# A change to a kernel

A Trainium2 kernel in Tile for eight cores. Each change is traced through the code before it is run; then its result is given, and at the end why.

## The inputs

From the reference program:

~~~python
kernel_name = 'mk_cond_seq_d1_seqx_r2_b22e02'
~~~

The reference program's inputs, by name, type and shape, before any split over the cores:

~~~text
x: bfloat16 [2, 2048, 576]
cond_1152: bfloat16 [2, 576]
L0_cond_W_qkv: bfloat16 [576, 1728]
L0_cond_b_qkv: bfloat16 [1728]
L0_cond_W_proj: bfloat16 [576, 576]
L0_cond_b_proj: bfloat16 [576]
L0_cond_W_fc1: bfloat16 [576, 2304]
L0_cond_b_fc1: bfloat16 [2304]
L0_cond_W_fc2: bfloat16 [2304, 576]
L0_cond_b_fc2: bfloat16 [576]
L0_cond_W_ada: bfloat16 [576, 3456]
L0_cond_b_ada: bfloat16 [3456]
~~~

## The kernel

This version passes the check below.

~~~python
import concourse.bass as bass
import concourse.tile as tile
from concourse import mybir
from concourse.masks import make_identity
from contextlib import ExitStack
BF = mybir.dt.bfloat16
F32 = mybir.dt.float32
ACT = mybir.ActivationFunctionType
ALU = mybir.AluOpType
B, L, C, H, D, FF = 2, 2048, 576, 16, 36, 2304
GROUPS = [list(range(8))]
KT = [(k * 128, min(128, C - k * 128)) for k in range(5)]
NS = 0.513
R = 64
EPS = 1e-6
def input_shard_spec():
    return {
        "x": (("core_a",), None, None),
        "cond_1152": (("core_a",), None),
    }
def kernel(tc, ins, outs):
    with ExitStack() as es:
        es.enter_context(tc.manual_schedule(engines={mybir.EngineType.PE, mybir.EngineType.Pool}))
        _body(tc, es, ins, outs)
class Misc:
    SWITCH = 218.0
    def __init__(self):
        self.tasks = []
        self.done = set()
        self.now = 0.0
        self.open = None
    def add(self, gen, tag=None, chain=None, cost=0.0, front=False):
        t = {"g": gen, "tag": tag, "chain": chain, "ready": 0.0, "cost": cost}
        if front:
            self.tasks.insert(front - 1, t)
        else:
            self.tasks.append(t)
    def left(self):
        return sum(max(0.0, t["cost"]) for t in self.tasks)
    def _pick(self, force):
        if self.open is not None:
            return self.open
        seen = set()
        best = None
        for t in self.tasks:
            if t["chain"] not in seen or t["chain"] is None:
                if t["ready"] <= self.now:
                    return t
                if best is None or t["ready"] < best["ready"]:
                    best = t
            seen.add(t["chain"])
        if force and best is not None:
            self.now = max(self.now, best["ready"])
            return best
        return None
    def step(self, force=False):
        t = self._pick(force)
        if t is None:
            return None
        try:
            v = next(t["g"])
        except StopIteration:
            self.tasks.remove(t)
            if t["tag"]:
                self.done.add(t["tag"])
            self.open = None
            return 0.0
        if isinstance(v, tuple):
            t["ready"] = self.now + v[1]
            self.open = None
            return 0.0
        self.open = t
        t["cost"] -= v
        self.now += v
        return v
    def run(self, budget):
        spent = 0.0
        while spent < budget:
            v = self.step()
            if v is None:
                break
            spent += v
        if spent:
            self.now += self.SWITCH
        return spent
    def need(self, tag):
        while tag not in self.done:
            assert self.step(force=True) is not None
    def seg(self, tag, n=1):
        t = next((t for t in self.tasks if t["tag"] == tag), None)
        while t is not None and n:
            v = next(t["g"], None)
            if v is None:
                self.tasks.remove(t)
                self.done.add(tag)
                return
            if isinstance(v, tuple):
                n -= 1
    def drain(self):
        while self.tasks:
            self.step(force=True)
def _body(tc, es, ins, outs):
    nc = tc.nc
    ec = es.enter_context
    x, cond, out = ins["x"], ins["cond_1152"], outs[0]
    w_qkv, b_qkv = ins["L0_cond_W_qkv"], ins["L0_cond_b_qkv"]
    w_proj, b_proj = ins["L0_cond_W_proj"], ins["L0_cond_b_proj"]
    w_fc1, b_fc1 = ins["L0_cond_W_fc1"], ins["L0_cond_b_fc1"]
    w_fc2, b_fc2 = ins["L0_cond_W_fc2"], ins["L0_cond_b_fc2"]
    w_ada, b_ada = ins["L0_cond_W_ada"], ins["L0_cond_b_ada"]
    cp = ec(tc.sbuf_pool(name="const", bufs=1))
    wk = ec(tc.sbuf_pool(name="work", bufs=2))
    ovA = ec(tc.sbuf_pool(name="ovA", bufs=1))
    ovB = ec(tc.sbuf_pool(name="ovB", bufs=1))
    ovX = ec(tc.sbuf_pool(name="ovX", bufs=1))
    psS = ec(tc.psum_pool(name="psS", bufs=2))
    psA = ec(tc.psum_pool(name="psA", bufs=1))
    psM = ec(tc.psum_pool(name="psM", bufs=2))
    def kn_aug(k):
        return 128 if k < 4 else 65
    def load_ktiled(dst, w, b, c0, c1, eng):
        eng.dma_start(out=dst[:, 0:4, :], in_=w[0:512, c0:c1].rearrange("(k p) c -> p k c", p=128))
        eng.dma_start(out=dst[0:64, 4, :], in_=w[512:576, c0:c1])
        eng.dma_start(out=dst[64:65, 4, :], in_=b[c0:c1].rearrange("(o c) -> o c", o=1))
    ET = mybir.EngineType
    start = ExitStack()
    start.enter_context(tc.manual_schedule(engines={ET.PE, ET.Pool, ET.DVE, ET.Activation, ET.SP}))
    ident = cp.tile([128, 128], BF, name="ident")
    make_identity(nc, ident[:])
    crow = cp.tile([1, C], BF, name="crow")
    nc.sync.dma_start(out=crow[:], in_=cond[:, :])
    wadaA = ovA.tile([128, 5, 2, C], BF, name="wadaA", offset=0)
    wadaB = ovB.tile([128, 5, 4, C], BF, name="wadaB", offset=0)
    def ada_w(kn, k, sec, c0, c1):
        return wadaA[0:kn, k, sec, c0:c1] if sec < 2 else wadaB[0:kn, k, sec - 2, c0:c1]
    xT = [cp.tile([128, 5, 512], BF, name=f"xT{rc}") for rc in range(4)]
    xr = [ovX.tile([128, 4, C], BF, name=f"xr{rc}", offset=4608 * rc) for rc in range(4)]
    def load_xr(rc, eng):
        eng.dma_start(out=xr[rc][:], in_=x[0, rc * 512:(rc + 1) * 512, :].rearrange("(t p) c -> p t c", p=128))
    def load_xT(rc, eng):
        rows = slice(rc * 512, (rc + 1) * 512)
        eng.dma_start_transpose(xT[rc][:, 0:4, :], x[0, rows, 0:512])
        eng.dma_start_transpose(xT[rc][:, 4:5, :], x[0, rows, 448:576])
    nc.sync.dma_start(out=xr[0][:, 0:2, :], in_=x[0, 0:256, :].rearrange("(t p) c -> p t c", p=128))
    wA = wadaA[:].rearrange("p k s c -> p k (s c)")
    nc.scalar.dma_start(out=wA[64:65, 4, :], in_=b_ada[0:1152].rearrange("(o c) -> o c", o=1))
    nc.scalar.dma_start(out=wA[0:64, 4, :], in_=w_ada[512:576, 0:1152])
    nc.scalar.dma_start(out=wA[:, 0:4, :], in_=w_ada[0:512, 0:1152].rearrange("(k p) c -> p k c", p=128))
    pid_s = nc.sync.partition_id()
    hg_s = nc.sync.snap(pid_s % 4)
    wraw = ovA.tile([128, 5, 3, 144], BF, name="wraw", offset=11520)
    braw = cp.tile([1, 3, 144], BF, name="braw")
    for s in range(3):
        c0 = hg_s * 144 + s * C
        nc.sync.dma_start(out=wraw[:, 0:4, s, :], in_=w_qkv[0:512, bass.ds(c0, 144)].rearrange("(k p) c -> p k c", p=128))
    nc.sync.dma_start(out=wraw[64:128, 4, :, :], in_=w_qkv[512:576, :].rearrange("p (s c) -> p s c", s=3)[:, :, bass.ds(hg_s * 144, 144)])
    nc.sync.dma_start(out=braw[:], in_=b_qkv[:].rearrange("(o s c) -> o s c", o=1, s=3)[:, :, bass.ds(hg_s * 144, 144)])
    pid_p = nc.gpsimd.partition_id()
    hg_p = nc.gpsimd.snap(pid_p % 4)
    zero = cp.tile([128, 512], BF, name="zero")
    nc.gpsimd.memset(zero[:], 0.0)
    onec = cp.tile([128, 1], BF, name="onec")
    nc.vector.memset(onec[:], 1.0)
    ones = cp.tile([1, 128], BF, name="ones")
    nc.vector.memset(ones[:], 1.0)
    twos = cp.tile([1, 64], BF, name="twos")
    nc.vector.memset(twos[:], 2.0)
    nhalf = cp.tile([128, 4], F32, name="nhalf")
    nc.vector.memset(nhalf[:], -0.5)
    wq = cp.tile([128, 5, 432], BF, name="wq")
    nc.vector.memset(wq[0:64, 4, :], 0.0)
    lcs = cp.tile([128, 4], BF, name="lcs")
    nc.vector.memset(lcs[:], -1.0)
    nc.vector.memset(lcs[:, 3:4], 0.0)
    lsh = cp.tile([128, 5, 4], BF, name="lsh")
    nc.vector.memset(lsh[:], 0.0)
    e3 = cp.tile([1, 4], BF, name="e3")
    nc.vector.memset(e3[:], 0.0)
    nc.vector.memset(e3[:, 3:4], 1.0)
    stg = [cp.tile([128, 8, 64], BF, name=f"stg{i}") for i in range(4)]
    for t in stg:
        nc.vector.memset(t[:, :, 36:64], 0.0)
        nc.vector.memset(t[:, 4:8, 36:37], 1.0)
    def pm():
        return psM.tile([128, 512], F32, name="pm", tag="pm")
    pc = pm()
    for k, (k0, kn) in enumerate(KT):
        nc.tensor.matmul(pc[0:kn, k:k + 1], crow[0:1, k0:k0 + kn], ones[0:1, 0:1], start=(k == 0), stop=True, skip_group_check=True)
    ccol = cp.tile([128, 5], F32, name="ccol")
    nc.vector.memset(ccol[:], 0.0)
    nc.vector.tensor_copy(ccol[:, 0:4], pc[:, 0:4])
    nc.vector.tensor_copy(ccol[0:64, 4:5], pc[0:64, 4:5])
    sg = cp.tile([128, 5], F32, name="sg")
    nc.scalar.activation(sg[:], ccol[:], ACT.Tanh, scale=0.5)
    for h in range(2):
        if h:
            nc.sync.dma_start(out=xr[0][:, 2:4, :], in_=x[0, 256:512, :].rearrange("(t p) c -> p t c", p=128))
        hs = slice(256 * h, 256 * h + 256)
        nc.sync.dma_start_transpose(xT[0][:, 0:4, hs], x[0, hs, 0:512])
        nc.sync.dma_start_transpose(xT[0][:, 4:5, hs], x[0, hs, 448:576])
    for rc in range(1, 4):
        load_xr(rc, nc.sync)
        load_xT(rc, nc.sync)
    nc.vector.tensor_scalar(sg[:], sg[:], 0.5, 0.5, ALU.mult, ALU.add)
    scol = cp.tile([128, 5], BF, name="scol")
    nc.vector.tensor_mul(scol[:], sg[:], ccol[:])
    nc.vector.memset(scol[64:65, 4:5], 1.0)
    nm2 = cp.tile([4, 1], F32, name="nm2")
    nc.vector.tensor_scalar(nm2[:], ident[0:4, 2:3], -1.0, None, ALU.mult)
    sbc = cp.tile([128, 5, 128], BF, name="sbc")
    v = cp.tile([128, 16, 4, 64], BF, name="v")
    nc.vector.memset(v[:, :, :, 36:64], 0.0)
    nc.vector.memset(v[:, :, :, 36:37], 1.0)
    def ada_cols(sec, tiles):
        pa = pm()
        for i, (j, o0, j0, jn) in enumerate(tiles):
            for k in range(5):
                nc.tensor.matmul(pa[o0:o0 + jn, j:j + 1], ada_w(kn_aug(k), k, sec, j0, j0 + jn), scol[0:kn_aug(k), k:k + 1],
                                 start=(i == 0 and k == 0), stop=(k == 4), skip_group_check=True)
        return pa
    MSA = [(k, 0, 128 * k, 128) for k in range(4)] + [(4, 64, 512, 64)]
    MLP = [(2 * b + h, 0, 288 * h + 128 * b, 128) for b in range(2) for h in range(2)] + [(4, 32 * h, 288 * h + 256, 32) for h in range(2)]
    aug = {}
    rsr = cp.tile([128, 16], F32, name="rsr")
    stt = {}
    def warm(n, late=False):
        pw = psA.tile([128, 512], F32, name="acc0") if late else psS.tile([128, 2, 512], F32, name="s")[:, 0, :]
        for _ in range(n):
            nc.tensor.matmul(pw[:, :], ident[:], zero[:], start=True, stop=True)
    mvs = {}
    junk = cp.tile([128, C], BF, name="junk")
    def mv_of(rc):
        if rc not in mvs:
            mvs[rc] = wk.tile([128, 4, 2], F32, name="mv1")
        return mvs[rc]
    def stats(rc, i0, i1):
        if rc not in stt:
            stt[rc] = wk.tile([128, 4, 12], F32, name="st1")
        for i in range(i0, i1):
            nc.vector.bn_stats(stt[rc][:, i, 0:6], xr[rc][:, i, 0:288])
            nc.vector.bn_stats(stt[rc][:, i, 6:12], xr[rc][:, i, 288:576])
    def aggr(rc, i0, i1):
        mv = mv_of(rc)
        for i in range(i0, i1):
            nc.vector.bn_aggr(mv[:, i, :], stt[rc][:, i, :])
    def stats_act(rc, i):
        mv = mv_of(rc)
        sm = wk.tile([128, 3], F32, name="sm")
        nc.scalar.activation(junk[:], xr[rc][:, i, :], ACT.Copy, accum_out=sm[:, 0:1])
        nc.scalar.activation(sm[:, 1:2], sm[:, 0:1], ACT.Copy, scale=-1.0 / C)
        nc.scalar.activation(mv[:, i, 0:1], sm[:, 0:1], ACT.Copy, scale=1.0 / C)
        nc.scalar.activation(junk[:], xr[rc][:, i, :], ACT.Square, bias=sm[:, 1:2], accum_out=sm[:, 2:3])
        nc.scalar.activation(mv[:, i, 1:2], sm[:, 2:3], ACT.Copy, scale=1.0 / C)
    ves = {}
    def stats_rs(rc, i0, i1):
        n = i1 - i0
        mv = mv_of(rc)
        ve = wk.tile([128, 4], F32, name="ve1")
        ves[rc] = ve
        nc.vector.tensor_scalar_add(ve[:, i0:i1], mv[:, i0:i1, 1], EPS)
        nc.gpsimd.tensor_tensor(rsr[:, 4 * rc + i0:4 * rc + i1], ve[:, i0:i1], nhalf[:, 0:n], ALU.pow)
        if (rc, i0) != (0, 2):
            aug[rc] = wk.tile([128, 4, 4], BF, name="aug")
        a = aug[rc]
        m = mv[:, i0:i1, 0:1]
        nc.vector.tensor_copy(a[:, i0:i1, 0:1], m)
        nc.vector.tensor_copy(a[:, i0:i1, 2:3], m)
        nc.vector.tensor_sub(a[:, i0:i1, 1:2], m, a[:, i0:i1, 0:1])
    def stats_std(rc, i0, i1):
        rs = rsr[:, 4 * rc + i0:4 * rc + i1]
        nc.vector.tensor_mul(aug[rc][:, i0:i1, 3:4], ves[rc][:, i0:i1].rearrange("p (a b) -> p a b", b=1), rs.rearrange("p (a b) -> p a b", b=1))
    def aug_rows(rc, i0, i1, e):
        pt = psM.tile([4, 4, 128], BF, name="pm", tag="pm")
        for i in range(i0, i1):
            nc.tensor.transpose(pt[:, i, :], aug[rc][:, i, :], ident[:])
        d = xT[rc][0:4, 4, 128 * i0:128 * i1], pt[:, i0:i1, :].rearrange("p a b -> p (a b)")
        if e == "a":
            nc.scalar.copy(*d)
        else:
            nc.vector.tensor_copy(*d)
    stats(0, 0, 2)
    aggr(0, 0, 2)
    stats_rs(0, 0, 2)
    stats_std(0, 0, 2)
    sc1 = cp.tile([128, 5], F32, name="sc1")
    warm(12)
    pa = ada_cols(1, MSA)
    nc.vector.tensor_scalar_add(sc1[:, 0:4], pa[:, 0:4], 1.0)
    nc.vector.tensor_scalar_add(sc1[64:128, 4:5], pa[64:128, 4:5], 1.0)
    pa = ada_cols(0, MSA)
    KR = [slice(0, 128)] * 4 + [slice(64, 128)]
    for k in (1, 3):
        nc.scalar.activation(wq[KR[k], k, :], wraw[KR[k], k, :, :].rearrange("p s c -> p (s c)"), ACT.Copy, scale=sc1[KR[k], k:k + 1])
    for k in (0, 2, 4):
        nc.vector.tensor_scalar(wq[KR[k], k, :], wraw[KR[k], k, :, :].rearrange("p s c -> p (s c)"), sc1[KR[k], k:k + 1], None, ALU.mult)
        if k == 0:
            nc.vector.tensor_copy(lsh[:, 0:4, 3], pa[:, 0:4])
            nc.vector.tensor_copy(lsh[64:128, 4, 3:4], pa[64:128, 4:5])
    warm(4)
    aug_rows(0, 0, 2, "a")
    pb = pm()
    nc.tensor.matmul(pb[0:4, 0:432], e3[:], braw[:].rearrange("p s c -> p (s c)"), start=True, stop=False)
    for k in range(5):
        nc.tensor.matmul(pb[0:4, 0:432], lsh[KR[k], k, :], wraw[KR[k], k, :, :].rearrange("p s c -> p (s c)"), start=False, stop=False)
    for i, k in enumerate((0, 1, 2, 3, 4)):
        nc.tensor.matmul(pb[0:4, 0:432], lcs[KR[k], :], wq[KR[k], k, :], start=False, stop=(i == 4))
    hi = cp.tile([4, 432], BF, name="hi")
    nc.vector.tensor_copy(hi[:], pb[0:4, 0:432])
    nc.vector.scalar_tensor_tensor(wq[0:4, 4, :], hi[:], nm2[:, 0:1], pb[0:4, 0:432], ALU.mult, ALU.add)
    load_ktiled(wadaB[:].rearrange("p k s c -> p k (s c)"), w_ada, b_ada, 1152, 3456, nc.sync)
    xown = cp.tile([128, 8, 288], BF, name="xown")
    wproj = cp.tile([128, 5, C], BF, name="wproj")
    load_ktiled(wproj, w_proj, b_proj, 0, C, nc.sync)
    w1 = cp.tile([128, 5, FF], BF, name="w1")
    for hf in range(2):
        nc.sync.dma_start(out=w1[:, hf:4:2, :], in_=w_fc1[288 * hf:288 * hf + 256, :].rearrange("(k p) c -> p k c", p=128))
        nc.sync.dma_start(out=w1[32 * hf:32 * hf + 32, 4, :], in_=w_fc1[288 * hf + 256:288 * hf + 288, :])
    nc.sync.dma_start(out=w1[64:65, 4, :], in_=b_fc1[:].rearrange("(o c) -> o c", o=1))
    w2 = cp.tile([128, 18, C], BF, name="w2")
    nc.sync.dma_start(out=w2[:], in_=w_fc2[:, :].rearrange("(k p) c -> p k c", p=128))
    b2 = cp.tile([1, C], BF, name="b2")
    nc.sync.dma_start(out=b2[:], in_=b_fc2[:].rearrange("(o c) -> o c", o=1))
    pid_v = nc.vector.partition_id()
    b2_v = nc.vector.snap((pid_v // 4) * 2)
    b4_v = nc.vector.snap((pid_v // 4) * 4)
    ot = [cp.tile([R, 640], BF, name=f"ot{i}") for i in range(2)]
    h2s = [cp.tile([128, 5, R], BF, name=f"h2{i}") for i in range(2)]
    flag = cp.tile([1, 1], mybir.dt.int32, name="flag")
    fl = cp.tile([128, 16], BF, name="fl")
    fla = cp.tile([128, 8, 16], BF, name="fla")
    qk = cp.tile([128, 4, L], BF, name="qk")
    def proj_mm(t, dst, c0, c1, k0, k1):
        rc, i = t // 4, t % 4
        for k in range(k0, k1):
            nc.tensor.matmul(dst, xT[rc][:, k, i * 128:(i + 1) * 128], wq[:, k, c0:c1], start=(k == 0), stop=(k == 4), skip_group_check=True)
    def heads(ap):
        return ap.rearrange("p (h d) -> p h d", d=36)
    def put_qk(t, ps, h0, h1):
        nc.vector.tensor_scalar(stg[t % 4][:, h0:h1, 0:36], heads(ps), rsr[:, t:t + 1], None, ALU.mult)
    def put_v(t, ps, e):
        if e == "a":
            nc.scalar.activation(v[:, t, :, 0:36], heads(ps), ACT.Copy, scale=rsr[:, t:t + 1])
        else:
            nc.vector.tensor_scalar(v[:, t, :, 0:36], heads(ps), rsr[:, t:t + 1], None, ALU.mult)
    def cols(ts, m0, m1):
        n = len(ts)
        ps = psM.tile([128, m1 - m0, n, 128], BF, name="pm", tag="pm")
        for i, t in enumerate(ts):
            for m in range(m0, m1):
                nc.tensor.transpose(ps[:, m - m0, i, :], stg[t % 4][:, 2 * m:2 * m + 2, :].rearrange("p a d -> p (a d)"), ident[:])
        nc.vector.tensor_copy(qk[:, m0:m1, ts[0] * 128:(ts[0] + n) * 128], ps[:].rearrange("p m i c -> p m (i c)"))
    def att_s(s, kt):
        st = psS.tile([128, 2, 2, 256], F32, name="s")
        for p in range(2):
            for a in range(2):
                for t in range(2):
                    k0 = kt * 128 + 64 * t
                    nc.tensor.matmul(st[64 * t:64 * t + 64, a, p, :], qk[64 * a:64 * a + 64, 2 + p, k0:k0 + 64], qk[64 * a:64 * a + 64, p, s * 256:(s + 1) * 256],
                                     start=(p == 0), stop=True, skip_group_check=True)
        pr = wk.tile([128, 2, 2, 256], BF, name="pr", bufs=5)
        nc.scalar.activation(pr[:], st[:], ACT.Exp, scale=1.0 / 6.0)
        return pr
    def att_v(pr, kt, acc):
        for p in range(2):
            for a in range(2):
                for t in range(2):
                    nc.tensor.matmul(acc[t][64 * a:64 * a + 64, p, :], v[64 * t:64 * t + 64, kt, 2 * p + a, :], pr[64 * t:64 * t + 64, a, p, :],
                                     start=(kt == 0 and p == 0), stop=(kt == 15), skip_group_check=True)
    def att_sum(acc):
        o = wk.tile([128, 2, 256], F32, name="o", bufs=1)
        nc.vector.tensor_copy(o[:], acc[0][:])
        ob = wk.tile([128, 2, 256], BF, name="ob")
        nc.vector.tensor_add(ob[:], o[:], acc[1][:])
        return ob
    send = [ovX.tile([R, 8, 144], BF, name=f"send{i}", offset=2304 * i) for i in range(2)]
    recv = [ovX.tile([R, 8, 144], BF, name=f"recv{i}", offset=4608 + 2304 * i) for i in range(2)]
    rall = cp.tile([128, 8, 8], F32, name="rall")
    def att_end(s, ob):
        sd = send[s % 2]
        if isinstance(ob, list):
            pt = psM.tile([128, 2, 2, 128], F32, name="pm", tag="pm")
            for i, o in enumerate(ob):
                for p in range(2):
                    for j in range(2):
                        nc.tensor.matmul(pt[:, j, p, :], o[:, p, 128 * j:128 * j + 128], ident[:], start=(i == p == j == 0), stop=(i == 1), skip_group_check=True)
        else:
            pt = psM.tile([128, 2, 2, 128], BF, name="pm", tag="pm")
            for p in range(2):
                for j in range(2):
                    nc.tensor.transpose(pt[:, j, p, :], ob[:, p, 128 * j:128 * j + 128], ident[:])
        pv = pt[:].rearrange("q j p (a d) -> q (j p a) d", d=64)
        r = rall[:, s, :].rearrange("q (h o) -> q h o", o=1)
        nc.vector.reciprocal(r, pv[:, :, 36:37])
        for hh in range(2):
            hs = slice(64 * hh, 64 * hh + 64)
            so = sd[:].rearrange("q (j o) c -> q j o c", o=2)[:, bass.ds(b2_v, 2), hh, :].rearrange("q j (h d) -> q j h d", d=36)
            nc.vector.tensor_tensor(so, pv[hs, :, 0:36].rearrange("q (j h) d -> q j h d", j=2),
                                    r[hs].rearrange("q (j h) o -> q j h o", j=2).to_broadcast([R, 2, 4, 36]), ALU.mult)
    def exchange(s):
        sd, rv = send[s % 2], recv[s % 2]
        with tc.collective(replica_groups=GROUPS, shared_outs=[rv[:]], sems=1) as cc:
            (sem,) = cc.sems
            inc = cc.remote_dma_broadcast_einops(rv[:], sd[:], remote_sem=sem, rearrange="R p S c -> S p R c")
            cc.wait_inc(sem, inc, acquire=[rv[:]])
    g1 = cp.tile([128, C], BF, name="g1")
    g2 = cp.tile([128, 288], F32, name="g2")
    sh2 = cp.tile([128, 5], F32, name="sh2")
    sc2 = cp.tile([128, 5], F32, name="sc2")
    def late_weights():
        nc.vector.tensor_copy(sbc[:], scol[:].rearrange("p (k o) -> p k o", o=1).to_broadcast([128, 5, 128]))
        for hf in range(2):
            cs = slice(hf * 288, (hf + 1) * 288)
            pg = pm()
            for k in range(5):
                kn = kn_aug(k)
                nc.tensor.matmul(pg[:, 0:288], sbc[0:kn, k, :], ada_w(kn, k, 2, cs.start, cs.stop), start=(k == 0), stop=(k == 4))
            nc.vector.tensor_copy(g1[:, cs], pg[:, 0:288])
            yield 5 * 288 * NS
        for sec, dst, one in ((4, sc2, 1.0), (3, sh2, 0.0)):
            pa = ada_cols(sec, MLP)
            nc.vector.tensor_scalar_add(dst[:, 0:4], pa[:, 0:4], one)
            nc.vector.tensor_scalar_add(dst[0:64, 4:5], pa[0:64, 4:5], one)
            yield 1400
        pg = pm()
        for k in range(5):
            kn = kn_aug(k)
            for hf in range(2):
                nc.tensor.matmul(pg[64 * hf:64 * hf + 64, 0:288], sbc[0:kn, k, 0:64], ada_w(kn, k, 5, 288 * hf, 288 * hf + 288),
                                 start=(k == 0), stop=(k == 4), skip_group_check=True)
        nc.vector.tensor_copy(g2[:], pg[:, 0:288])
        yield 5 * 288 * NS
        for k in range(5):
            kn = kn_aug(k)
            nc.vector.tensor_mul(wproj[0:kn, k, :], wproj[0:kn, k, :], g1[0:kn, :])
            yield 1.0
    state = {"tail": False}
    MLP_COST = 7400.0
    def mlp(c, tail):
        q0 = 256 * c
        yield ("gap", 2200.0 if tail else 6500.0)
        o_ = ot[c % 2]
        nc.vector.tensor_copy(o_[:, 0:576].rearrange("p (r c) -> p r c", c=144), recv[c % 2][:, bass.ds(b4_v, 4), :])
        pt = psM.tile([128, 5, R], BF, name="pm", tag="pm")
        for k in range(5):
            nc.tensor.transpose(pt[:, k, :], o_[:, k * 128:(k + 1) * 128], ident[0:R, 0:R])
        oT = wk.tile([128, 5, R], BF, name="oT")
        nc.vector.tensor_copy(oT[:], pt[:])
        x1 = ovA.tile([128, 288], F32, name=f"x1{c % 2}", offset=9216 + 1152 * (c % 2))
        st = wk.tile([128, 12], F32, name="st2")
        yield 200.0
        yield ("gap", 900.0)
        pp = pm()
        for k in range(5):
            kn = kn_aug(k)
            for hf in range(2):
                nc.tensor.matmul(pp[64 * hf:64 * hf + 64, 0:288], oT[0:kn, k, :], wproj[0:kn, k, 288 * hf:288 * hf + 288],
                                 start=(k == 0), stop=(k == 4), skip_group_check=True)
        nc.vector.tensor_add(x1[:], pp[:, 0:288], xown[:, c, :])
        nc.vector.bn_stats(st[:, 0:6], x1[:])
        nc.vector.tensor_copy(st[0:64, 6:12], st[64:128, 0:6])
        nc.vector.tensor_copy(st[64:128, 6:12], st[0:64, 0:6])
        mv = wk.tile([128, 2], F32, name="mv2")
        nc.vector.bn_aggr(mv[:], st[:])
        ve = wk.tile([128, 1], F32, name="ve2")
        nc.vector.tensor_scalar_add(ve[:], mv[:, 1:2], EPS)
        rs = wk.tile([128, 1], F32, name="rs2")
        nc.gpsimd.tensor_tensor(rs[:], ve[:], nhalf[:, 0:1], ALU.pow)
        xm = wk.tile([128, 288], BF, name="xm")
        nc.vector.tensor_scalar(xm[:], x1[:], mv[:, 0:1], rs[:, 0:1], ALU.subtract, ALU.mult)
        yield 5 * 288 * NS
        yield ("gap", 2600.0)
        pt = psM.tile([128, 3, 128], BF, name="pm", tag="pm")
        h2 = h2s[c % 2]
        for b in range(3):
            n = 32 if b == 2 else 128
            nc.tensor.transpose(pt[0:n, b, :], xm[:, 128 * b:128 * b + n], ident[:])
        for k in range(6):
            o0 = 32 if k == 5 else 0
            n = 128 if k < 4 else 32
            src = pt[0:n, k // 2, 64 * (k % 2):64 * (k % 2) + 64]
            j = min(k, 4)
            a = h2[o0:o0 + n, j, :], src, sc2[o0:o0 + n, j:j + 1], sh2[o0:o0 + n, j:j + 1]
            nc.vector.tensor_scalar(*a, ALU.mult, ALU.add)
        g = ovA.tile([128, 18, R], BF, name=f"g{c % 2}", offset=4608 * (c % 2))
        yield 200.0
        yield ("gap", 1100.0)
        tl = state["tail"]
        for f0, n in ((0, 6), (6, 6), (12, 6)):
            w = n * R
            pf = psS.tile([128, 2, 512], F32, name="s")[:, 0, :] if tl and f0 == 6 else pm()
            for i in range(n):
                for k in range(5):
                    kn = kn_aug(k)
                    nc.tensor.matmul(pf[:, i * R:(i + 1) * R], w1[0:kn, k, (f0 + i) * 128:(f0 + i + 1) * 128], h2[0:kn, k, :],
                                     start=(k == 0 and i == 0), stop=(k == 4), skip_group_check=True)
                if i % 2 and i < n - 1:
                    yield 350.0
            gd = g[:, f0:f0 + n, :].rearrange("p a b -> p (a b)")
            xb = wk.tile([128, 384], BF, name="xb")
            if tl:
                nc.scalar.activation(gd, pf[:, 0:w], ACT.Gelu_apprx_tanh)
            else:
                nc.vector.tensor_copy(xb[:], pf[:, 0:w])
                t = wk.tile([128, 384], BF, name="t")
                nc.vector.tensor_mul(t[:], xb[:], xb[:])
                nc.vector.tensor_scalar(t[:], t[:], 0.7978845608 * 0.044715, 0.7978845608, ALU.mult, ALU.add)
                nc.vector.tensor_mul(t[:], t[:], xb[:])
                th = wk.tile([128, 384], BF, name="th")
                nc.scalar.activation(th[:], t[:], ACT.Tanh)
                nc.vector.scalar_tensor_tensor(gd, th[:], 1.0, xb[:], ALU.add, ALU.mult)
            yield 350.0
            yield ("gap", 0.0)
        if tail:
            guard_reduce()
        yield ("gap", 1500.0)
        y = wk.tile([128, 288], BF, name="y")
        py = psS.tile([128, 2, 512], F32, name="s")[:, 0, :] if tl else pm()
        for k in range(18):
            for hf in range(2):
                nc.tensor.matmul(py[64 * hf:64 * hf + 64, 0:288], g[:, k, :], w2[:, k, hf * 288:(hf + 1) * 288], start=(k == 0), stop=False, skip_group_check=True)
            if k % 4 == 3:
                yield 4 * 288 * NS
                if tl:
                    yield ("gap", 0.0)
        for hf in range(2):
            nc.tensor.matmul(py[64 * hf:64 * hf + 64, 0:288], (ones if tl else twos)[:, 0:64], b2[:, hf * 288:(hf + 1) * 288], start=False, stop=True, skip_group_check=True)
        yt = wk.tile([128, 288], F32, name="yt")
        nc.vector.scalar_tensor_tensor(yt[:], py[:, 0:288], 1.0 if tl else 0.5, g2[:], ALU.mult, ALU.mult)
        nc.vector.tensor_add(y[:], yt[:], x1[:])
        yield 3 * 288 * NS
        ev = ovB.tile([128, 8, 288], BF, name=f"every{c % 2}", offset=4608 * (c % 2))
        with tc.collective(replica_groups=GROUPS, shared_outs=[ev[:]], sems=1) as cc:
            (sem,) = cc.sems
            inc = cc.remote_dma_broadcast_einops(ev[:], y[:], remote_sem=sem, repeat="R p c -> S p R c")
            cc.wait_inc(sem, inc, acquire=[ev[:]])
        for b in range(2):
            for hf in range(2):
                e = nc.scalar if tail and hf else nc.sync
                e.dma_start(out=out[b, q0:q0 + 256, hf * 288:(hf + 1) * 288].rearrange("(t p) f -> p t f", p=64),
                            in_=ev[64 * hf:64 * hf + 64, 4 * b:4 * b + 4, :])
    LO, HI = 1e-25, 1e25
    def guard_send():
        rr = rall[:].rearrange("q s h -> q (s h)")
        ok = wk.tile([128, 64], F32, name="ok", bufs=1)
        nc.vector.tensor_scalar(ok[:], rr, LO, None, ALU.is_ge)
        nc.vector.scalar_tensor_tensor(ok[:], rr, HI, ok[:], ALU.is_le, ALU.mult)
        okm = wk.tile([128, 1], F32, name="okm", bufs=1)
        nc.vector.tensor_reduce(okm[:], ok[:], mybir.AxisListType.X, ALU.min)
        nc.vector.tensor_copy(fl[:], okm[:].to_broadcast([128, 16]))
    def guard_reduce():
        m = wk.tile([128, 1], F32, name="flm", bufs=1)
        nc.vector.tensor_reduce(m[:], fla[:].rearrange("p r c -> p (r c)"), mybir.AxisListType.X, ALU.min)
        mb = wk.tile([128, 1], BF, name="flb", bufs=1)
        nc.vector.tensor_copy(mb[:], m[:])
        ps = pm()
        nc.tensor.matmul(ps[0:1, 0:1], mb[:], onec[:], start=True, stop=True)
        nc.vector.tensor_scalar(flag[:], ps[0:1, 0:1], 127.5, None, ALU.is_lt)
    def exchange_flags():
        with tc.collective(replica_groups=GROUPS, shared_outs=[fla[:]], sems=1) as cc:
            (sem,) = cc.sems
            inc = cc.remote_dma_broadcast_einops(fla[:], fl[:], remote_sem=sem, repeat="R p c -> S p R c")
            cc.wait_inc(sem, inc, acquire=[fla[:]])
    def again():
        mx = wk.tile([128, 4, 16, 2], F32, name="mx", bufs=1)
        for t in range(16):
            for h in range(4):
                a, p = h % 2, h // 2
                for c in range(2):
                    ps = psS.tile([128, 2, 512], F32, name="s")
                    for j in range(2):
                        k0 = 1024 * c + 512 * j
                        nc.tensor.matmul(ps[:, j, :], qk[64 * a:64 * a + 64, p, t * 128:(t + 1) * 128], qk[64 * a:64 * a + 64, 2 + p, k0:k0 + 512], start=True, stop=True)
                    nc.vector.tensor_reduce(mx[:, h, t, c:c + 1], ps[:].rearrange("p a b -> p (a b)"), mybir.AxisListType.X, ALU.max)
        nm = wk.tile([128, 4, 16], F32, name="nm", bufs=1)
        nc.vector.tensor_tensor(nm[:], mx[:, :, :, 0], mx[:, :, :, 1], ALU.max)
        nb = wk.tile([128, 64], BF, name="nb", bufs=1)
        nc.vector.tensor_scalar(nb[:], nm[:].rearrange("p a b -> p (a b)"), -1.0, None, ALU.mult)
        pt = psM.tile([64, 128], BF, name="pm", tag="pm")
        nc.tensor.transpose(pt[:], nb[:], ident[:])
        nT = wk.tile([64, 128], BF, name="nT", bufs=1)
        nc.vector.tensor_copy(nT[:], pt[:])
        for h in range(4):
            a, p = h % 2, h // 2
            nc.sync.dma_start(out=qk[64 * a + 36:64 * a + 37, p, :].rearrange("o (t l) -> o t l", l=128), in_=nT[16 * h:16 * h + 16, :])
        for s in range(8):
            acc = [psA.tile([128, 2, 256], F32, name=f"acc{t}") for t in range(2)]
            for kt in range(16):
                att_v(att_s(s, kt), kt, acc)
            att_end(s, att_sum(acc))
            exchange(s)
            for _ in mlp(s, False):
                pass
    M = Misc()
    def one(fn, cost):
        def gen():
            fn()
            yield cost
        return gen()
    def bank(i):
        return pm() if i < 2 else psA.tile([128, 512], F32, name=f"acc{i - 2}")
    banks = [bank(i) for i in range(4)]
    for t in range(2):
        proj_mm(t, banks[t][:, 0:432], 0, 432, 0, 4)
    stats(0, 2, 3)
    stats_act(0, 3)
    for t in range(2):
        proj_mm(t, banks[t][:, 0:432], 0, 432, 4, 5)
        put_qk(t, banks[t][:, 0:288], 0, 8)
    aggr(0, 2, 3)
    stats_rs(0, 2, 4)
    for t in range(2, 4):
        proj_mm(t, banks[t][:, 0:432], 0, 432, 0, 4)
    stats(1, 0, 1)
    stats_std(0, 2, 4)
    stats_act(1, 2)
    put_v(0, banks[0][:, 288:432], "a")
    put_v(1, banks[1][:, 288:432], "a")
    cols((0,), 0, 4)
    cols((1,), 0, 4)
    stats(1, 1, 2)
    aggr(1, 0, 2)
    stats_act(1, 3)
    aug_rows(0, 2, 4, "a")
    xq = x[0].rearrange("(c q) f -> q c f", c=8)
    for hf in range(2):
        nc.gpsimd.dma_start(out=xown[64 * hf:64 * hf + 64, :, :], in_=xq[bass.ds(hg_p * R, R), :, 288 * hf:288 * hf + 288])
    def first_rows():
        for t in range(2, 4):
            proj_mm(t, banks[t][:, 0:432], 0, 432, 4, 5)
            put_qk(t, banks[t][:, 0:288], 0, 8)
            put_v(t, banks[t][:, 288:432], "a")
        stats_rs(1, 0, 4)
        cols((2,), 0, 4)
        cols((3,), 0, 4)
        for t in send:
            nc.gpsimd.memset(t[:], 0.0)
    for t in ot:
        nc.vector.memset(t[:, 576:640], 0.0)
        nc.vector.memset(t[:, 576:577], 1.0)
    for t in h2s:
        nc.vector.memset(t[64:65, 4, :], 1.0)
    def kv_tile(t):
        if t % 4 == 0:
            stats_std(t // 4, 0, 4)
            aug_rows(t // 4, 0, 4, "v")
        ps = pm()
        proj_mm(t, ps[:, 0:288], 144, 432, 0, 4)
        proj_mm(t, ps[:, 0:288], 144, 432, 4, 5)
        put_qk(t, ps[:, 0:144], 4, 8)
        put_v(t, ps[:, 144:288], "v")
        rc, i = t // 4 + 1, t % 4
        if rc < 4:
            if i < 3:
                stats(rc, i, i + 1)
                aggr(rc, i, i + 1)
            else:
                stats_rs(rc, 0, 4)
            if i == 1:
                stats_act(rc, 3)
    def q_tiles(ts):
        def gen():
            ps = pm()
            for i, t in enumerate(ts):
                proj_mm(t, ps[:, 144 * i:144 * i + 144], 0, 144, 0, 5)
                yield 5 * 144 * NS
            for i, t in enumerate(ts):
                put_qk(t, ps[:, 144 * i:144 * i + 144], 0, 4)
            yield ("gap", 1200.0)
            cols(ts, 0, 2)
            yield 400.0
        return gen()
    M.add(one(first_rows, 1200.0), "t3", cost=1200)
    for t in range(4, 16, 2):
        if t > 4:
            M.add(one(lambda t=t: cols((t - 2, t - 1), 2, 4), 270.0), f"t{t - 1}", cost=270)
        for u in (t, t + 1):
            M.add(one(lambda u=u: kv_tile(u), 5 * 288 * NS), f"k{u}", cost=5 * 288 * NS)
    M.add(one(lambda: cols((14, 15), 2, 4), 270.0), "t15", cost=270)
    for t in range(2):
        M.done.add(f"t{t}")
    for t in range(4, 16, 3):
        M.add(q_tiles((t, t + 1, t + 2)), f"q{t}", chain="q", cost=1500)
    M.add(late_weights(), "late", cost=5500)
    def q_need(s):
        t = 2 * s + 1
        return f"q{4 + (t - 4) // 3 * 3}" if t >= 4 else f"t{t}"
    def share(per):
        avail, best = M.left(), None
        for s in range(max(0, (per - 4) // 8), 8):
            t = 8 * (s + 1) + 4
            if f"mlp{s}" in M.done or any(k["tag"] == f"mlp{s}" for k in M.tasks):
                continue
            if t > 63:
                break
            r = (avail - KEEP) / max(1, t - per)
            best = r if best is None else min(best, r)
            avail += MLP_COST
        r = (avail - TAIL) / (64 - per)
        return max(200.0, r if best is None else min(best, r))
    def beside(per, owed):
        if per < 6:
            return 0.0, owed
        rate = share(per)
        spent = M.run(rate + owed)
        return spent, max(-400.0, min(400.0, owed + rate - spent))
    TAIL, KEEP = 5000.0, 4000.0
    owed = 0.0
    pend, acc = [], None
    for per in range(64):
        if per % 8 == 0:
            M.need(q_need(per // 8))
        slots = [((2 * per + i) // 16, (2 * per + i) % 16) for i in range(2)]
        new = []
        for (s, kt) in slots:
            M.need(f"t{kt | 1}")
            new.append((s, kt, att_s(s, kt)))
        early = per >= 8 and pend and pend[0][1] == 0
        if early:
            spent, owed = beside(per, owed)
        for (s, kt, pr) in pend:
            if kt == 0:
                acc = [psA.tile([128, 2, 256], F32, name=f"acc{t}") for t in range(2)]
            att_v(pr, kt, acc)
            if kt == 15:
                ob = att_sum(acc)
                def fin(s=s, ob=ob):
                    yield ("gap", 1500.0)
                    att_end(s, ob)
                    yield 300.0
                    exchange(s)
                    M.add(mlp(s, False), f"mlp{s}", chain=f"mlp{s % 2}", cost=MLP_COST)
                M.add(fin(), chain="end", cost=300, front=1)
        pend = new
        M.now += 1050.0
        if per < 8:
            M.need(f"t{min(15, 2 * per + 3)}")
            if 0 < per < 6:
                M.need(f"k{2 * per + 5}")
            if per == 5:
                start.close()
        if not early:
            spent, owed = beside(per, owed)
        M.now += max(0.0, 760.0 - spent)
    for (s, kt, pr) in pend:
        att_v(pr, kt, acc)
    state["tail"] = True
    ob = [wk.tile([128, 2, 256], BF, name="ob") for _ in range(2)]
    nc.vector.tensor_copy(ob[0][:], acc[0][:])
    nc.scalar.copy(ob[1][:], acc[1][:])
    gd = wk.tile([1, 4], BF, name="gd", bufs=1)
    nc.scalar.activation(gd[:], ob[1][0:1, 0, 0:4], ACT.Gelu_apprx_tanh)
    M.run(800.0)
    att_end(7, ob)
    exchange(7)
    guard_send()
    exchange_flags()
    M.add(mlp(7, True), "mlp7")
    M.seg("mlp7")
    warm(5, True)
    M.seg("mlp6")
    warm(5, True)
    M.seg("mlp7")
    M.seg("mlp6")
    M.seg("mlp7")
    M.seg("mlp6", 5)
    M.seg("mlp7")
    M.seg("mlp6", 9)
    M.seg("mlp7", 99)
    M.drain()
    bad = nc.values_load(flag[0:1, 0:1], min_val=0, max_val=1)
    with tc.If(bad > 0):
        again()
~~~

## The check

Each version is built for the chip and then run in the instruction-level simulator with its race detector on. The run must end, and the outputs must be finite and agree with the reference within bounds. A version can fail by a data race, a semaphore race, a deadlock, NaN or inf, wrong values, a read of memory that it has not written, or a refusal by the build. The simulator fills memory that was never written with NaN and refuses most reads of bytes that still belong to an earlier tile. Tile gives a tile its slot at its first write; tiles of one tag take their slots in the order in which the code first writes them, while other ready work may be reordered; a deadlock over slots is found when the kernel is built. The race detector takes semaphore waits and drains, with what follows from them, as order. Queue order serves between TensorE's matmuls and transposes, except in the row-tile case below; on another engine it does not order a compute instruction's write after an earlier compute instruction's read, whatever the distance. It also counts as data races, when nothing orders them, two engines on one PSUM bank and 32-partition quadrant, reads included; two matmuls from different row tiles of one tiling mode into one bank and quadrant; and two Pool instructions in which different Q7 cores both read or both write the same 16 partitions, the cores being counted from each operand's start partition. A wait on an engine's compute instruction covers its earlier compute instructions. Most reads of SBUF or PSUM bytes last written under another tensor's name are refused, padding included.

## Change 1, to the kernel above

~~~diff
--- before.py
+++ after.py
@@ -434,12 +434,28 @@
             nc.vector.tensor_mul(wproj[0:kn, k, :], wproj[0:kn, k, :], g1[0:kn, :])
             yield 1.0
     state = {"tail": False}
+    later, mid = [], []
+    def later_act():
+        for t in later:
+            next(t)
+            mid.append(t)
+        later.clear()
+    def later_vec():
+        for t in mid:
+            next(t)
+        mid.clear()
+    def flush():
+        later_vec()
+        later_act()
+        later_vec()
     MLP_COST = 7400.0
     def mlp(c, tail):
         q0 = 256 * c
-        yield ("gap", 2200.0 if tail else 6500.0)
+        yield ("gap", 2200.0 if tail else 6000.0)
         o_ = ot[c % 2]
         nc.vector.tensor_copy(o_[:, 0:576].rearrange("p (r c) -> p r c", c=144), recv[c % 2][:, bass.ds(b4_v, 4), :])
+        yield 1.0
+        yield ("gap", 500.0)
         pt = psM.tile([128, 5, R], BF, name="pm", tag="pm")
         for k in range(5):
             nc.tensor.transpose(pt[:, k, :], o_[:, k * 128:(k + 1) * 128], ident[0:R, 0:R])
@@ -448,7 +464,7 @@
         x1 = ovA.tile([128, 288], F32, name=f"x1{c % 2}", offset=9216 + 1152 * (c % 2))
         st = wk.tile([128, 12], F32, name="st2")
         yield 200.0
-        yield ("gap", 900.0)
+        yield ("gap", 700.0)
         pp = pm()
         for k in range(5):
             kn = kn_aug(k)
@@ -465,10 +481,12 @@
         nc.vector.tensor_scalar_add(ve[:], mv[:, 1:2], EPS)
         rs = wk.tile([128, 1], F32, name="rs2")
         nc.gpsimd.tensor_tensor(rs[:], ve[:], nhalf[:, 0:1], ALU.pow)
+        yield 5 * 288 * NS
+        yield ("gap", 2000.0)
         xm = wk.tile([128, 288], BF, name="xm")
         nc.vector.tensor_scalar(xm[:], x1[:], mv[:, 0:1], rs[:, 0:1], ALU.subtract, ALU.mult)
-        yield 5 * 288 * NS
-        yield ("gap", 2600.0)
+        yield 1.0
+        yield ("gap", 600.0)
         pt = psM.tile([128, 3, 128], BF, name="pm", tag="pm")
         h2 = h2s[c % 2]
         for b in range(3):
@@ -483,7 +501,7 @@
             nc.vector.tensor_scalar(*a, ALU.mult, ALU.add)
         g = ovA.tile([128, 18, R], BF, name=f"g{c % 2}", offset=4608 * (c % 2))
         yield 200.0
-        yield ("gap", 1100.0)
+        yield ("gap", 1500.0)
         tl = state["tail"]
         for f0, n in ((0, 6), (6, 6), (12, 6)):
             w = n * R
@@ -496,23 +514,29 @@
                 if i % 2 and i < n - 1:
                     yield 350.0
             gd = g[:, f0:f0 + n, :].rearrange("p a b -> p (a b)")
-            xb = wk.tile([128, 384], BF, name="xb")
+            xb = wk.tile([128, 384], BF, name="xb", bufs=4)
             if tl:
                 nc.scalar.activation(gd, pf[:, 0:w], ACT.Gelu_apprx_tanh)
             else:
                 nc.vector.tensor_copy(xb[:], pf[:, 0:w])
-                t = wk.tile([128, 384], BF, name="t")
+                t = wk.tile([128, 384], BF, name="t", bufs=4)
                 nc.vector.tensor_mul(t[:], xb[:], xb[:])
                 nc.vector.tensor_scalar(t[:], t[:], 0.7978845608 * 0.044715, 0.7978845608, ALU.mult, ALU.add)
                 nc.vector.tensor_mul(t[:], t[:], xb[:])
-                th = wk.tile([128, 384], BF, name="th")
-                nc.scalar.activation(th[:], t[:], ACT.Tanh)
-                nc.vector.scalar_tensor_tensor(gd, th[:], 1.0, xb[:], ALU.add, ALU.mult)
+                def gelu(gd=gd, t=t, xb=xb):
+                    th = wk.tile([128, 384], BF, name="th")
+                    nc.scalar.activation(th[:], t[:], ACT.Tanh)
+                    yield
+                    nc.vector.scalar_tensor_tensor(gd, th[:], 1.0, xb[:], ALU.add, ALU.mult)
+                    yield
+                later.append(gelu())
             yield 350.0
             yield ("gap", 0.0)
         if tail:
             guard_reduce()
-        yield ("gap", 1500.0)
+        yield ("gap", 1000.0 if tl else 3000.0)
+        if not tl:
+            flush()
         y = wk.tile([128, 288], BF, name="y")
         py = psS.tile([128, 2, 512], F32, name="s")[:, 0, :] if tl else pm()
         for k in range(18):
@@ -714,6 +738,8 @@
         for (s, kt) in slots:
             M.need(f"t{kt | 1}")
             new.append((s, kt, att_s(s, kt)))
+            if kt % 2 == 0:
+                later_act()
         early = per >= 8 and pend and pend[0][1] == 0
         if early:
             spent, owed = beside(per, owed)
@@ -736,13 +762,13 @@
             M.need(f"t{min(15, 2 * per + 3)}")
             if 0 < per < 6:
                 M.need(f"k{2 * per + 5}")
-            if per == 5:
-                start.close()
         if not early:
             spent, owed = beside(per, owed)
+        later_vec()
         M.now += max(0.0, 760.0 - spent)
     for (s, kt, pr) in pend:
         att_v(pr, kt, acc)
+    flush()
     state["tail"] = True
     ob = [wk.tile([128, 2, 256], BF, name="ob") for _ in range(2)]
     nc.vector.tensor_copy(ob[0][:], acc[0][:])
@@ -759,14 +785,18 @@
     warm(5, True)
     M.seg("mlp6")
     warm(5, True)
+    M.seg("mlp7", 2)
+    M.seg("mlp6")
     M.seg("mlp7")
     M.seg("mlp6")
+    M.seg("mlp6")
     M.seg("mlp7")
-    M.seg("mlp6", 5)
+    M.seg("mlp6", 3)
     M.seg("mlp7")
     M.seg("mlp6", 9)
     M.seg("mlp7", 99)
     M.drain()
+    start.close()
     bad = nc.values_load(flag[0:1, 0:1], min_val=0, max_val=1)
     with tc.If(bad > 0):
         again()
~~~

### Trace

1. Hunks in order, without judgement.
 - 434: adds lists `later`, `mid`, helpers `later_act`, `later_vec`, `flush`. The first mlp gap becomes 6000. A 500 gap now separates the `ot[c%2]` write from its transposes (psM "pm").
 - 448: gap 900 becomes 700.
 - 465: `xm` is cut off from the `rs2` pow by a 2000 gap. `mv2` and `rs2` live across it.
 - 483: gap 1100 becomes 1500.
 - 496: `xb` and `t` get bufs=4. Tanh and the final multiply move into generator `gelu`. `th` keeps 2 slots.
 - y stage: gap 1000 or 3000, plus `flush()` when not `tl`.
 - 714/736: `later_act()` after the even-kt `att_s`; `later_vec()` at the period's end; `start.close()` removed at per 5; `flush()` after the loop.
 - 759: new `seg` sequence; `start.close()` after `M.drain()`.

2. Generators. The first `next(t)` in `later_act` runs the tile call and Tanh and stops at the first `yield`. `later_vec`'s `next` runs the multiply and stops at the second. Each generator gets exactly two calls, because both lists are cleared. The defaults `gd=gd, t=t, xb=xb` bind per block, so the next block's rebinding does no harm. `flush` does vec, act, vec and leaves both lists empty.

3. Is `g` complete before fc2 reads it? The reads are `g[:, k, :]` in the py loop. Just before stands `if not tl: flush()`, so all three `gd` writes are earlier in code, and Tile records each as a dependency. With `tl` true, ACT writes `gd` at once. If mlp6 fixes `tl` false before the tail, its own flush still runs. No column of `g` is unwritten.

4. Manual order now covers DVE, Activation and SP to the end. Data dependencies point backwards in code, so they form no cycle. Slots are the exception: a write may wait for a release by an access that stands later in code. The deferred tiles are the candidates: `xb`, `t`, `th`, `mv2`, `rs2`.

5. Could a fifth `xb` be written before the first one's deferred multiply? DVE would then wait on its own later instruction. A block costs three times 350, so 1050. A block queued in period N gets its Tanh after the first `att_s` of N+1 and its multiply at the end of N+1, so blocks of two periods can be pending.
 At per 6, `left()` is about 6000 for q plus 5500. The s=6 term is (11500 + 44400 − 4000)/54 ≈ 961, and the minimum is taken, so the rate starts below 1000, with `owed` capped at 400. About 1400 is spent in a period, hence one or two blocks, and 3 to 4 pending over two. One mlp also has only three blocks before its flush. Five would need two mlps in their gelu stage within two periods; successive mlps are eight periods apart. `M.need` at per%8 meets q tasks that stand ahead in the list. Four slots suffice.

6. `th` has 2 slots. Suppose `later` holds three: the third Tanh waits for the first multiply. DVE work before that multiply needs PE results, which need `pr` of the previous period, whose Exp is earlier on ACT. The current odd-kt Exp feeds only the next period's `att_v`. The st slot for the odd `att_s` was released by an older Exp. ACT stalls and then continues; no cycle closes. Inside `flush`, the multiplies follow directly.

7. `mv2`, `rs2` (2 slots each) now live from statistics to `xm`. Chains `mlp0` and `mlp1` admit one running mlp each, so two holders. In the tail mlp7 has no chain, so mlp5 must be gone.

8. Is mlp5 gone by per 64? It is added at about per 49. A period is about 2000 to 2230 on `M.now`. Gap 6000 ends about per 52; 500 and 700 bring pp to 54; 2000, 600 and 1500 bring the blocks to about 58. 3150 at some 1200 to 1600 per period ends near 60; gap 3000 ends at 62. fc2 costs about 2800. At per 62 avail is about 9500, so the rate is (9500 − 5000)/2 plus 400, about 2650, and per 63 takes the rest. One period of slip leaves rate 4500 at per 63, which still finishes it. The margin is about one period, an estimate rather than an exact run.

9. Tail segments. A `tl` mlp has 6 + 3 + 1 + 4 = 14 gaps. mlp6 receives 1+1+1+1+3+9 = 16, so it ends before `seg("mlp7", 99)`. mlp6's `py` may hold one psS slot across gaps while mlp7's second `pf` takes the other; both fit in two. pm tiles are released within a segment. `seg` empties the task list, so a stale `M.open` is not stepped by `drain`.

10. Recv and ot. `o_` reads `recv[c%2]` about three periods after the exchange; `exchange(c+2)` comes 16 periods later. `ot[c%2]` has the other parity for the neighbour. No read moved past its overwriter.

11. Space. `xb` and `t` add 2 × 2 × 768 = 3072 bytes. With 32-byte rounding: const about 122944 (w1 23040, w2 20736, xT 20480, qk 16384, v 8192 and the rest); work about 30400 (pr 10240, xb and t 6144); ovA 15840, ovB 23040, ovX 18432. The sum is 210656. The Trainium skill's SBUF page gives 224 KiB less 16 KiB of scratch per partition, about 208 KiB. About 2,200 bytes remain, so it fits, narrowly.

12. Races and operands. The Tanh and the multiply keep their engines and SBUF operands. Neither touches PSUM, so no bank conflict is added. ACT reading `t` and DVE reading `th` are tracked tiles. The skill's DVE page warns that the DVE drain does not make a same-engine read safe; Tile's semaphores for `xb` supply that order. SP's output DMAs wait for `ev` in code order, alike on all cores.

13. Weighing. No certain fault was found. The riskiest new access is the deferred read of `xb` against its slot's reuse, closed by `bufs=4` with `later_vec()` each period and `flush()` before fc2. A slot deadlock, by mlp5 lingering or blocks piling up, is next, then the narrow space. The forecast is a pass.

Verdict before the run: it passes the check (chance of passing: 77 in 100).

### Result

The version deadlocked.

~~~text
concourse.bass_interp.DeadlockException: Deadlock detected!
Tile x11_4641 (needed by I-4664, InstTensorTensor from kernel.py::474) is waiting for a slot of tag 'offset=10368 bytes=1152 bufs=1 align_bytes=32' of pool 'ovA' (bufs=1); all of that tag's slots are held by x11_4366.
If the tiles on a line above must be live at the same time, raise bufs= for their tag or give some of them another tag.
If tiles on the same bytes must be live at the same time, give one of them other bytes, for example with offset= or a larger ring window.
Core 0, ins I-4665, InstBNStats from kernel.py::475 deadlocked waiting for instruction I-4664, InstTensorTensor from kernel.py::474 to complete in instruction I-4665
Core 0, ins I-4666, InstTensorCopy from kernel.py::476 deadlocked waiting for instruction I-4665, InstBNStats from kernel.py::475 to complete in instruction I-4666
Core 0, ins I-4667, InstTensorCopy from kernel.py::477 deadlocked waiting for instruction I-4665, InstBNStats from kernel.py::475 to complete in instruction I-4667
Core 0, ins I-4667, InstTensorCopy from kernel.py::477 deadlocked waiting for instruction I-4666, InstTensorCopy from kernel.py::476 to start in instruction I-4667
Core 0, ins I-4669, InstBNStatsAggregate from kernel.py::479 deadlocked waiting for instruction I-4666, InstTensorCopy from kernel.py::476 to complete in instruction I-4669
Core 0, ins I-4669, InstBNStatsAggregate from kernel.py::479 deadlocked waiting for instruction I-4665, InstBNStats from kernel.py::475 to complete in instruction I-4669
Core 0, ins I-4669, InstBNStatsAggregate from kernel.py::479 deadlocked waiting for instruction I-4667, InstTensorCopy from kernel.py::477 to complete in instruction I-4669
Core 0, ins I-4671, InstTensorScalarPtr from kernel.py::481 deadlocked waiting for instruction I-4669, InstBNStatsAggregate from kernel.py::479 to complete in instruction I-4671
[cut]
~~~

## Trying a fix

The message, cut after several waits, says that the `x11` needed by I-4664, `nc.vector.tensor_add(x1[:], ...)`, waits for offset 10368, that is 9216 + 1152, held by an earlier `x11`. Odd mlps share it. Chain `mlp1` keeps mlp1, mlp3 and mlp5 apart, but `mlp7` is added without a chain and `seg` ignores chains, so the holder is likely mlp5. The longer path of seven waits, with 500, 2000 and 3000 among them, spreads it over more periods; `share` also leaves 5000 unspent. Its last read, `nc.vector.tensor_add(y[:], yt[:], x1[:])`, then stands behind mlp7's write on DVE, whose order is now fixed because `start.close()` moved. The repair tried here finishes mlp5, and by the same rule mlp4 before mlp6, ahead of the tail. `seg` does this without advancing mlp6, but must clear `open`.

~~~diff
--- before.py
+++ after.py
@@ -88,4 +88,5 @@
             assert self.step(force=True) is not None
     def seg(self, tag, n=1):
+        self.open = None
         t = next((t for t in self.tasks if t["tag"] == tag), None)
         while t is not None and n:
@@ -770,4 +771,6 @@
         att_v(pr, kt, acc)
     flush()
+    for s in (4, 5):
+        M.seg(f"mlp{s}", 99)
     state["tail"] = True
     ob = [wk.tile([128, 2, 256], BF, name="ob") for _ in range(2)]
~~~

Every remaining read of the old `x10` and `x11` now precedes the tail's writes. The preceding `flush()` empties both lists, so at most three new `xb` blocks are pending before mlp5's own flush; four slots hold them. No space is added. Clearing `open` prevents `M.run(800.0)` from stepping a removed task. A PSUM slot still held by a half-finished mlp6, or another fault in the cut part of the message, is the remaining risk, smaller than the evidence for this cause. Chance of passing: 82 in 100.

The patched version passed the check.

The run confirms that finishing mlp4 and mlp5 before the tail cures the fault for the check; the patched version was not run on a chip. It does not prove that the mlp4 pass or `self.open = None` was needed, since neither was tested alone. What is left of mlp5 no longer interleaves with `M.run(800.0)` or `att_end(7, ob)`. Finishing it just before `M.add(mlp(7, True), "mlp7")` would also put its reads ahead of mlp7's write.

## Why change 1 failed

In manual order a write to a one-slot window has to stand behind the last read, on the same engine, of the tile that holds it. The slot rule comes from the message, the order from the code. `M.drain()` would emit what the tail left of mlp5 only after mlp7. Before the change, non-tail gaps summed to 12600, not 14300, so mlp5 had likely finished by then. `start.close()` at per 5 had ended DVE's manual order, but PE was in code order in both versions: fc2 matmuls of mlp5 left for the drain would stand behind mlp7's transposes, which need its `x1`, and so would close the same cycle.

On a chip. The build stops while the instructions are being ordered, so no program exists and nothing reaches a chip.

The trace in hindsight. Step 8 asked the right question, "Is mlp5 gone by per 64?", and closed it with an estimate whose own margin was one period. Its rescue, "per 63 takes the rest" and "rate 4500 at per 63, which still finishes it", does not hold. `run` breaks when `step()` returns None, and `_pick` skips a task whose `ready` is later than `now`, so a larger budget does not carry mlp5 through the 3000 gap once no other task is ready. Moreover `TAIL, KEEP = 5000.0, 4000.0` plans to leave work over, and mlp6 competes for the budget.

Step 4 listed the deferred tiles that wait for slots and left out `x1`, although its window has one slot per parity. Step 7 treated mlp5's end as required only for `mv2` and `rs2`. Step 9's "`seg` empties the task list" holds only if mlp5 is already gone: `seg` removes only the named task, and `drain` takes the others. The patched version leaves `later_act`, `later_vec` and the four `xb` and `t` slots of step 5 unchanged.

To carry over. When a change lengthens a deferred task's gaps and keeps an engine in code order to the end, check by code, not by a time estimate, that each holder of a one-slot window is emitted to its last read before the next writer. A budget that stops at an unready task cannot make up lost gap time.
